# A change to a kernel

A Trainium2 kernel in raw Bass. Each change is traced through the code before it is run; then its result is given, and at the end why.

## The inputs

From the reference program:

~~~python
kernel_name = 'mk_gnn_ffn_d2_gnn_r16_11a3be'
~~~

The reference program's inputs, by name, type and shape:

~~~text
x: float32 [3125, 256]
src: int32 [53125]
dst: int32 [53125]
L0_gnn_Wq: float32 [256, 256]
L0_gnn_bq: float32 [256]
L0_gnn_Wk: float32 [256, 256]
L0_gnn_bk: float32 [256]
L0_gnn_Wv: float32 [256, 256]
L0_gnn_bv: float32 [256]
L0_gnn_Wp: float32 [256, 256]
L0_gnn_bp: float32 [256]
L0_gnn_ln_g: float32 [256]
L0_gnn_ln_b: float32 [256]
L0_gnn_W1: float32 [1024, 256]
L0_gnn_b1: float32 [1024]
L0_gnn_W2: float32 [256, 1024]
L0_gnn_b2: float32 [256]
L0_ffn_Wg: float32 [256, 8]
L0_ffn_bg: float32 [8]
L0_ffn_W1: float32 [8, 256, 1024]
L0_ffn_b1: float32 [8, 1024]
L0_ffn_W2: float32 [8, 1024, 256]
L0_ffn_b2: float32 [8, 256]
L1_gnn_W1: float32 [256, 512]
L1_gnn_a_src1: float32 [4, 128]
L1_gnn_a_dst1: float32 [4, 128]
L1_gnn_b1: float32 [512]
L1_gnn_W2: float32 [512, 512]
L1_gnn_a_src2: float32 [4, 128]
L1_gnn_a_dst2: float32 [4, 128]
L1_gnn_b2: float32 [512]
L1_gnn_W3: float32 [512, 256]
L1_gnn_a_src3: float32 [1, 256]
L1_gnn_a_dst3: float32 [1, 256]
L1_gnn_b3: float32 [256]
L1_gnn_M1: float32 [256, 256]
L1_gnn_mb1: float32 [256]
L1_gnn_M2: float32 [256, 128]
L1_gnn_mb2: float32 [128]
L1_gnn_M3: float32 [128, 256]
L1_gnn_mb3: float32 [256]
L1_ffn_Wr: float32 [256, 8]
L1_ffn_br: float32 [8]
L1_ffn_ln_g: float32 [8, 256]
L1_ffn_ln_b: float32 [8, 256]
L1_ffn_W1: float32 [8, 256, 1024]
L1_ffn_b1: float32 [8, 1024]
L1_ffn_W2: float32 [8, 1024, 256]
L1_ffn_b2: float32 [8, 256]
~~~

## The kernel

This version passes the check below. Parts that the changes do not touch are left out, as marked.

~~~python
from contextlib import ExitStack
import numpy as np
import concourse.bass as bass
from concourse import mybir
F32, BF16, I32, U32 = mybir.dt.float32, mybir.dt.bfloat16, mybir.dt.int32, mybir.dt.uint32
ALU = mybir.AluOpType
ACT = mybir.ActivationFunctionType
AX = mybir.AxisListType
P = 128
N, C, EDGES = 3125, 256, 53125
TILES = -(-N // P)
LAST = N - (TILES - 1) * P
PAIRS = -(-EDGES // (2 * P))
ITEMS = PAIRS + TILES - 1
SUBS = 2 * ITEMS
SUBP = -(-SUBS // P) * P
BLK = SUBP // P
GB = PAIRS // 2
NOWHERE = 4000
BIG = 1.0e30
HEADS0, HD0 = 8, 32
HID = 1024
# ... lines 23 to 28 stand in the diff
    def __init__(self, eng, sem):
        self.eng, self.sem, self.base, self.local, self.per, self.start, self.turns = eng, sem, 0, 0, None, 0, 0
    def loop(self, turns, per):
        self.start, self.per, self.turns = self.base + self.local, per, turns
        return self
    def at(self, t):
        self.base, self.local = self.start + t * self.per, 0
    def over(self):
        self.base, self.local = self.start + self.turns * self.per, 0
    def mark(self, ins):
        self.local += 1
        assert self.per is None or self.local <= self.per or isinstance(self.base, int), "chain"
        ins.then_inc(self.sem, 1)
# ... lines 42 to 52 left out
def free(t):
    return t + 1
def sweep(eng, n, step):
    with eng.Fori(0, n // 2) as i:
        step(2 * i, 0)
        step(2 * i + 1, 1)
    if n % 2:
        step(n - 1, 0)
def staggered(eng, n, steps, order=None, unrolled=False):
# ... lines 62 to 80 left out
def ringed(eng, n, ring, steps):
    assert n % ring == 0
    depth = len(steps) - 1
    steps = [s if s else (lambda t, r, i: None) for s in steps]
# ... lines 85 to 96 left out
class Kit:
    def __init__(self, nc, ctx, ins, out):
        self.nc, self.ctx, self.ins, self.out = nc, ctx, ins, out
        sb, dram = self.sb, self.dram
        self.ps = [ctx.enter_context(nc.psum_tensor(f"ps{i}", [P, 512], F32)) for i in range(8)]
        self.ident = sb("ident", [P, P], F32)
        self.ones = sb("ones", [P, P], F32)
        self.before = sb("before", [P, P], F32)
        self.iota_row = sb("iota_row", [P, 256], F32)
        self.iota_p = sb("iota_p", [P, 1], F32)
# ... lines 107 to 109 left out
        self.item_tile = sb("item_tile", [1, ITEMS + 8], I32)
        self.src_of = sb("src_of", [P, SUBP], I32)
# ... lines 112 to 114 left out
        self.dst_rows = dram("dst_rows", [SUBP, P], BF16)
        self.src_rows = dram("src_rows", [SUBP, P], BF16)
        self.key_rows = dram("key_rows", [SUBP + 1, P], F32)
        self.off_rows = dram("off_rows", [SUBP, P], F32)
# ... lines 119 to 126 stand in the diff
        return self.nc.dram_tensor(name, shape, dt, kind="Internal").ap()
class Phase:
    def __init__(self, k, name):
# ... lines 130 to 137 left out
    def sem(self, name):
        self.sems.append(self.k.nc.alloc_semaphore(name=f"{self.name}_{name}"))
        return self.sems[-1]
    def sb(self, name, shape, dt=F32):
        return self.ctx.enter_context(self.k.nc.sbuf_tensor(f"{self.name}_{name}", shape, dt))
    def block(self):
        return self.ctx.enter_context(self.k.nc.Block())
def wide(row):
    return row.rearrange("(a c) -> a c", a=1).to_broadcast([P, row.shape[0]])
def phase_constants(k, rstd, shift):
    nc = k.nc
    with Phase(k, "const") as ph:
        cleared, base, link = ph.sem("cleared"), ph.sem("base"), ph.sem("link")
        loaded = [ph.sem(f"loaded{g}") for g in range(TILES // 5)]
        m = Moments(k, ph, k.x, 1e-5, rstd, shift)
        block = ph.block()
        @block.gpsimd
        def _(pool):
            nc.gpsimd.memset(k.x[:, TILES - 1, :], 0.0).then_inc(cleared, 1)
            nc.gpsimd.iota(k.iota_row[:], pattern=[[1, 256]], base=0, channel_multiplier=0,
                           allow_small_or_imprecise_dtypes=True).then_inc(base, 1)
            nc.gpsimd.iota(k.iota_p[:], pattern=[[0, 1]], base=0, channel_multiplier=1,
                           allow_small_or_imprecise_dtypes=True).then_inc(base, 1)
        @block.vector
        def _(dve):
            v, c = nc.vector, Chain(dve, link)
            v.memset(k.ones[:], 1.0)
            v.memset(k.item_tile[:], 0)
            dve.wait_ge(base, 2)
            v.tensor_scalar(k.ident[:], k.iota_row[:, 0:P], k.iota_p[:, 0:1], None, ALU.is_equal)
            v.tensor_scalar(k.before[:], k.iota_row[:, 0:P], k.iota_p[:, 0:1], None, ALU.is_gt)
            for g in range(TILES // 5):
                dve.wait_ge(loaded[g], 32 if g == TILES // 5 - 1 else 16)
                m.tiles(v, c, 5 * g)
            m.finish(dve, v, c)
        @block.scalar
        def _(act):
            m.roots(act)
        @block.sync
        def _(sp):
            for g in range(TILES // 5):
                n = 5 if g < TILES // 5 - 1 else 4
                sp.dma_start(k.x[:, 5 * g:5 * g + n, :],
                             k.ins["x"][5 * g * P:(5 * g + n) * P, :].rearrange("(t p) c -> p t c", p=P)).then_inc(loaded[g], 16)
            sp.wait_ge(cleared, 1)
            sp.dma_start(k.x[0:LAST, TILES - 1, :], k.ins["x"][(TILES - 1) * P:N, :]).then_inc(loaded[-1], 16)
            sp.wait_ge(loaded[-1], 32)
def phase_items(k):
    nc = k.nc
    tail = EDGES - (PAIRS - 1) * 2 * P
    with Phase(k, "items") as ph:
# ... lines 189 to 199 left out
        hi_i = ph.sb("hi_i", [P, SUBP], I32)
# ... lines 201 to 206 left out
        fed, made, link, stored, rows_out = ph.sem("fed"), ph.sem("made"), ph.sem("link"), ph.sem("stored"), ph.sem("rows_out")
        block = ph.block()
        kb = [(0, P), (P, ITEMS - P)]
        @block.gpsimd
        def _(pool):
            nc.gpsimd.memset(dst_i[:], NOWHERE).then_inc(filled, 1)
            nc.gpsimd.memset(src_i[:], 0).then_inc(filled, 1)
            nc.gpsimd.iota(iota_k[:], pattern=[[1, ITEMS]], base=0, channel_multiplier=0,
                           allow_small_or_imprecise_dtypes=True).then_inc(iotas, 1)
            nc.gpsimd.iota(lim[:], pattern=[[P, TILES - 1]], base=P, channel_multiplier=0,
                           allow_small_or_imprecise_dtypes=True).then_inc(iotas, 1)
# ... lines 218 to 318 left out
    def tiles(self, v, c, t0):
        for j in range(5):
            c.mark(v.bn_stats(self.stats[:, j:j + 1, :], self.src[:, t0 + j:t0 + j + 1, 0:C]))
        c.wait()
        for j in range(5):
            c.mark(v.bn_aggr(self.both[:, t0 + j, :], self.stats[:, j, :]))
        c.wait()
# ... lines 326 to 338 left out
        link = ph.sem("link")
        block = ph.block()
# ... lines 341 to 359 left out
        def _(act):
            m.roots(act)
def phase_dense(k, name, kb, outs, stage, per_stage, evac, per_evac, loads=(), sb=(), stores=(), exps=None, evac_act=None, ahead=None):
    nc = k.nc
    with Phase(k, name) as ph:
        ph.buf = {n: ph.sb(n, shape, dt) for n, shape, dt in sb}
# ... lines 366 to 370 left out
        link_s, link_e, stored = ph.sem("link_s"), ph.sem("link_e"), ph.sem("stored")
        ph.capped, ph.exped, ph.summed, ph.divided = (ph.sem(s) for s in ("capped", "exped", "summed", "divided"))
        pst = [k.ps[0], k.ps[1]]
        pso = [[k.ps[2 + s * len(outs) + j] for j in range(len(outs))] for s in range(2)]
        block = ph.block()
        nload = 0
        @block.sync
        def _(sp):
            for dst, src in loads:
                sp.dma_start(ph.buf[dst][:] if isinstance(dst, str) else dst, src).then_inc(loaded, 16)
            for last, dst, src in stores:
                sp.wait_ge(taken, ready(last))
                if evac_act:
                    sp.wait_ge(act_taken, ready(last))
                sp.dma_start(dst, src).then_inc(stored, 16)
            if loads:
                sp.wait_ge(loaded, 16 * len(loads))
            if stores:
                sp.wait_ge(stored, 16 * len(stores))
# ... lines 390 to 430 left out
        def _(pe):
            pe.sem_inc(turned, 2)
            pe.sem_inc(made, 2)
            if loads:
                pe.wait_ge(loaded, 16 * len(loads))
            def turn_step(t, slot):
                pe.wait_ge(staged, ready(t))
                pe.wait_ge(copied, free(t))
                for b in range(kb):
                    mm = nc.tensor.transpose(pst[slot][:, b * P:(b + 1) * P], staged_tile[:, slot, b * P:(b + 1) * P],
                                             k.ident[:])
                mm.then_inc(turned, 1)
            def product_step(t, slot):
                pe.wait_ge(copied, ready(t))
                pe.wait_ge(taken, free(t))
                if evac_act:
                    pe.wait_ge(act_taken, free(t))
                for j, (w, width) in enumerate(outs):
                    wt = ph.buf[w] if isinstance(w, str) else w
                    for b in range(kb):
                        mm = nc.tensor.matmul(pso[slot][j][:, 0:width], turned_tile[:, slot, b * P:(b + 1) * P],
                                              wt[:, b, 0:width], start=(b == 0), stop=(b == kb - 1))
                mm.then_inc(made, 1)
            staggered(pe, TILES, [turn_step, product_step])
def weights(w):
    return w.rearrange("(b p) n -> p b n", p=P)
# ... lines 457 to 463 left out
def tile_stores(table, src, width):
    out = []
    for g in range(0, TILES, 5):
        out.append((g + 4, table[g * P:(g + 5) * P, 0:width].rearrange("(t p) c -> p t c", p=P), src[:, g:g + 5, 0:width]))
    return out
def phase_qkv(k, rstd, shift):
# ... lines 470 to 474 left out
    phase_dense(
        k, "qkv", 2, [("wq", C), ("wkv", 2 * C)], stage_normed(k, k.x, rstd, shift), 0, evac, 1,
        sb=[("wq", [P, 2, C], F32), ("wkv", [P, 2, 2 * C], F32), ("bq", [P, C], F32), ("bkv", [P, 2 * C], F32)],
        loads=[("wq", weights(a["L0_gnn_Wq"])), ("wkv", weights(a["L0_gnn_Wkv"])),
               ("bq", wide(a["L0_gnn_bq"])), ("bkv", wide(a["L0_gnn_bkv"]))],
        stores=tile_stores(k.kv_table, k.acc, 2 * C))
def load_batches(sp, used, credits, tables, row_in, between=lambda: None):
    def load(b, slot):
        for table, tile in tables:
            sp.dma_start(tile[:, slot, :], item_rows(table, 4 * b, 4)).then_inc(row_in[slot], 16)
    load(0, 0)
    load(1, 1)
    between()
    with sp.Fori(0, ITEMS // 8 - 1) as i:
        for slot in range(2):
            sp.wait_ge(used, i * 8 + (4 * slot + 4 + credits))
            load(2 * i + (2 + slot), slot)
def phase_attention_edges(k):
    nc = k.nc
    RING = 8
    S = 4
    W = C + HEADS0
    with Phase(k, "edges0") as ph:
        rows = ph.sb("rows", [P, RING, 2, 2 * C])
        index = ph.sb("index", [P, RING, 2], I32)
        dst_row = ph.sb("dst_row", [P, 2, 4 * 256], BF16)
        minus_p, one_col, warm = ph.sb("minus_p", [P, 1]), ph.sb("one_col", [P, 1]), ph.sb("warm", [P, 1])
        hot_t = ph.sb("hot_t", [P, S, 256])
        hot = ph.sb("hot", [P, S, 2 * P])
# ... lines 504 to 512 stand in the diff
        hot_t_made, q_made, multiplied, reduced, clipped, exped, hot_made, weighted, summed, added = (
            ph.sem(s) for s in ("hot_t_made", "q_made", "multiplied", "reduced", "clipped", "exped", "hot_made",
                                "weighted", "summed", "added"))
        link_a, link_h = ph.sem("link_a"), ph.sem("link_h")
        psq, pso = k.ps[0:S], k.ps[S:2 * S]
# ... lines 518 to 530 stand in the diff
                pool.wait_ge(indexed, t + 1)
                apart(ph, pool)
                for s in range(2):
                    nc.gpsimd.indirect_dma_start(rows[:, r, s, :], None, k.kv_table,
                                                 bass.IndirectOffsetOnAxis(ap=index[:, r, s:s + 1], axis=0)
                                                 ).then_inc(gathered[r], 16)
                if isinstance(t, int) and t == 1:
                    nc.gpsimd.memset(k.acc[:, :, 0:W], 0.0).then_inc(cleared, 1)
            for r in range(RING):
# ... lines 540 to 544 left out
        def _(act):
            act.sem_inc(hot_t_made, S)
            act.sem_inc(exped, S)
            act.sem_inc(hot_made, S)
            def one_hot_t(t, r, i):
                act.wait_ge(row_in[r // 4], (i + 1) * 16)
                act.wait_ge(q_made, free(t))
# ... lines 552 to 554 left out
                act.activation(hot_t[:, r % S, :], hot_t[:, r % S, :], ACT.Relu, bias=one_col[:, 0:1], scale=-1.0
                               ).then_inc(hot_t_made, 1)
            def exps(t, r, i):
                act.wait_ge(clipped, ready(t, S))
                act.wait_ge(summed, free(t))
                act.activation(out_rows[:, r % S, :, C:W], score[:, r % S, :].rearrange("p (s h) -> p s h", s=2),
                               ACT.Exp).then_inc(exped, 1)
            def one_hot(t, r, i):
                for s in range(2):
                    last = act.activation(hot[:, r % S, s * P:(s + 1) * P], k.iota_row[:, 0:P], ACT.Abs,
                                          bias=k.dst_in[:, bass.ds(2 * t + s, 1)], scale=-1.0)
                last.then_inc(link_h, 1)
                act.wait_ge(link_h, t + 1)
                act.activation(hot[:, r % S, :], hot[:, r % S, :], ACT.Relu, bias=one_col[:, 0:1], scale=-1.0
                               ).then_inc(hot_made, 1)
# ... lines 570 to 576 stand in the diff
        def _(pe):
            pe.sem_inc(q_made, S)
            pe.sem_inc(summed, S)
            def q_of_edges(t, r, i):
                n = pe.value_load(k.item_tile[0:1, bass.ds(t, 1)], min_val=0, max_val=TILES - 1)
                pe.wait_ge(hot_t_made, ready(t, S))
                pe.wait_ge(multiplied, free(t))
                for s in range(2):
                    mm = nc.tensor.matmul(psq[r % S][:, s * C:(s + 1) * C], hot_t[:, r % S, s * P:(s + 1) * P],
                                          row(k.h, n, 0, C), start=True, stop=True)
                mm.then_inc(q_made, 1)
            def sums(t, r, i):
                pe.wait_ge(weighted, ready(t, S))
                pe.wait_ge(exped, ready(t, S))
                pe.wait_ge(hot_made, ready(t, S))
                pe.wait_ge(added, free(t))
                for s in range(2):
                    mm = nc.tensor.matmul(pso[r % S][:, 0:W], hot[:, r % S, s * P:(s + 1) * P], out_rows[:, r % S, s, :],
                                          start=(s == 0), stop=(s == 1))
                mm.then_inc(summed, 1)
            ringed(pe, ITEMS, RING, [q_of_edges, None, None, None, None, sums])
        @block.vector
# ... lines 599 to 605 stand in the diff
            def stage_index(t, r):
                v.tensor_copy(index[:, r, :], k.src_of[:, bass.ds(2 * t, 2)]).then_inc(indexed, 1)
            def multiply(t, r, i):
                dve.wait_ge(gathered[r], (i + 1) * 32)
                dve.wait_ge(q_made, ready(t, S))
                dve.wait_ge(reduced, t + S - 1)
                v.tensor_tensor(prod[:, r % 2, :], psq[r % S][:, 0:2 * C], rows[:, r, :, 0:C], ALU.mult).then_inc(multiplied, 1)
            def reduce(t, r, i):
                dve.wait_ge(multiplied, ready(t, S))
                dve.wait_ge(exped, free(t))
# ... lines 616 to 620 left out
            def weigh(t, r, i):
                dve.wait_ge(summed, free(t))
                dve.wait_ge(exped, ready(t, S))
# ... lines 624 to 627 left out
            def add(t, r, i):
# ... lines 629 to 633 left out
                dve.wait_ge(added, t + S)
                v.tensor_tensor(row(k.acc, n, 0, W), row(k.acc, n, 0, W), pso[r % S][:, 0:W], ALU.add
                                ).then_inc(added, 1)
# ... lines 637 to 641 left out
def phase_attention_out(k, rstd, shift):
# ... lines 643 to 656 left out
    phase_dense(k, "proj", 2, [("wp", C)], stage, 2, evac, 2,
                sb=[("wp", [P, 2, C], F32), ("bp", [P, C], F32), ("den", [P, 2, HEADS0], F32), ("feat", [P, 2, C], F32)],
                loads=[("wp", weights(a["L0_gnn_Wp"])), ("bp", wide(a["L0_gnn_bp"]))])
class Ffn:
    def __init__(self, ph, sets):
        self.w1, self.w2 = ph.sb("w1", [P, sets, 2, HID]), ph.sb("w2", [P, sets, HID // P, C])
        self.b1 = ph.sb("b1", [P, EXPERTS, HID // P])
        self.rows, self.turned = ph.sb("rows", [P, 2, 2, C]), ph.sb("turned", [P, 2, 2, GROUP])
        self.hidden = ph.k.acc[:].rearrange("p t w -> p (t w)")[:, 0:2 * HID // P * GROUP].rearrange("p (s j n) -> p s j n", s=2, j=HID // P)
        self.rows_ready, self.turns, self.copies = ph.sem("rows_ready"), ph.sem("turns"), ph.sem("copies")
        self.ups, self.gelus, self.downs, self.taken = (ph.sem(s) for s in ("ups", "gelus", "downs", "taken"))
        self.rows_in, self.up_in, self.down_in = ([ph.sem(f"{n}{s}") for s in range(2)] for n in ("rows_in", "up_in", "down_in"))
# ... lines 669 to 671 left out
def ffn_tensor(k, f, pe, n, wait_rows, wait_up, wait_down, multi, first, tail=GROUP):
    nc = k.nc
    pst, psh, pso = [k.ps[0], k.ps[1]], k.ps[2:2 + BANKS], [k.ps[6], k.ps[7]]
    pe.sem_inc(f.turns, 2)
# ... lines 676 to 680 left out
    def turn(t, slot):
        wait_rows(pe, t, slot)
        pe.wait_ge(f.copies, free(t))
        for s in range(width(t) // P):
            for b in range(2):
                mm = nc.tensor.transpose(pst[slot][:, b * GROUP + s * P:b * GROUP + (s + 1) * P],
# ... lines 687 to 710 left out
    staggered(pe, n, [turn, up, down], unrolled=not multi)
def turned_copy(k, f, dve, n, of, tail=GROUP):
    v = k.nc.vector
    dve.sem_inc(f.copies, 2)
    def copy(t, slot):
# ... lines 716 to 718 left out
        ps = k.ps[slot]
# ... lines 720 to 724 left out
        else:
            last = v.tensor_copy(f.turned[:, slot, :, 0:m], ps[:, 0:2 * GROUP].rearrange("p (b n) -> p b n", b=2)[:, :, 0:m])
        last.then_inc(f.copies, 1)
    return copy
def ffn_scalar(k, f, act, n, expert, tail=GROUP, unrolled=False):
    act.sem_inc(f.gelus, BANKS)
    def gelu(t, slot):
        m = tail if isinstance(t, int) and t == n - 1 else GROUP
        e = expert(t)
        act.wait_ge(f.downs, free(t))
        for q in range(BANKS):
            act.wait_ge(f.ups, (t + 1) * BANKS + q + 1)
            for j in (2 * q, 2 * q + 1):
                last = act.activation(f.hidden[:, slot, j, 0:m], k.ps[2 + q][:, j % 2 * GROUP:j % 2 * GROUP + m],
                                      ACT.Gelu, bias=e(j))
            last.then_inc(f.gelus, 1)
# ... lines 741 to 746 left out
def phase_node_ffn(k, rstd, shift):
    nc, a = k.nc, k.ins
    groups, tail = -(-TILES // 2), P if TILES % 2 else GROUP
    with Phase(k, "ffn0") as ph:
        f = Ffn(ph, 1)
        part = ph.sb("part", [P, 2, 2, C])
        ln_g, ln_b, b2 = ph.sb("g", [P, 2]), ph.sb("b", [P, 2]), ph.sb("b2", [P, C])
        b1_rows = ph.sb("b1_rows", [HID // P, P])
        link = ph.sem("link")
        block = ph.block()
        loads = [(b1_rows[:], a["L0_gnn_b1"].rearrange("(j q) -> j q", q=P)),
# ... lines 758 to 763 left out
        def _(sp):
            for dst, src in loads:
                sp.dma_start(dst, src).then_inc(f.weights_in, 16)
            sp.wait_ge(f.weights_in, 16 * len(loads))
        @block.tensor
        def _(pe):
            def turn_biases():
                pe.wait_ge(f.weights_in, 16 * len(loads))
                nc.tensor.transpose(k.ps[7][:, 0:HID // P], b1_rows[:], k.ident[0:HID // P, 0:HID // P]).then_inc(f.biases_turned, 1)
                pe.wait_ge(f.biases_turned, 2)
            ffn_tensor(k, f, pe, groups, lambda e, t, s: e.wait_ge(f.rows_ready, ready(t)),
                       lambda e, t, s: None, lambda e, t, s: None, False, turn_biases, tail)
        @block.scalar
        def _(act):
            act.wait_ge(f.biases_turned, 1)
            act.copy(f.b1[:, 0, :], k.ps[7][:, 0:HID // P]).then_inc(f.biases_turned, 1)
            act.wait_ge(f.biases_turned, 2)
            ffn_scalar(k, f, act, groups, lambda t: lambda j: f.b1[:, 0, j:j + 1], tail, True)
        @block.vector
        def _(dve):
# ... lines 784 to 786 left out
            dve.wait_ge(f.weights_in, 16 * len(loads))
            c = Chain(dve, link).loop(groups, 2)
            def tiles(t):
                return tail // P if isinstance(t, int) and t == groups - 1 else 2
            def stage(t, slot):
                dve.wait_ge(f.turns, free(t))
                for s in range(tiles(t)):
                    last = v.tensor_scalar(f.rows[:, slot, s, :], row(k.h, 2 * t + s, 0, C), rstd[:, bass.ds(2 * t + s, 1)],
                                           shift[:, bass.ds(2 * t + s, 1)], ALU.mult, ALU.add)
                last.then_inc(f.rows_ready, 1)
# ... lines 797 to 807 left out
            staggered(dve, groups, [stage, turned_copy(k, f, dve, groups, of, tail), None, take], unrolled=True)
class Route:
    def __init__(self, k, ctx, name):
        def sb(n, shape, dt):
# ... lines 812 to 818 stand in the diff
    def stage(ph, t, slot, dst, c):
        for d in (row(k.h, t, 0, C), dst):
            last = nc.vector.tensor_scalar(d, row(k.x, t, 0, C), rstd[:, bass.ds(t, 1)], shift[:, bass.ds(t, 1)],
                                           ALU.mult, ALU.add)
        return last
    def evac(ph, t, slot, ps, c):
# ... lines 825 to 834 stand in the diff
        ix = ph.sb("ix", [P, TILES, EXPERTS], U32)
        which = ph.sb("which", [P, TILES, 2])
        both, incl, pos, tmp = (ph.sb(n, [P, TILES, EXPERTS]) for n in ("both", "incl", "pos", "tmp"))
        zero = ph.sb("zero", [P, TILES])
        real = ph.sb("real", [P, TILES])
        e2, r1 = ph.sb("e2", [P, TILES]), ph.sb("r1", [P, TILES])
# ... lines 841 to 849 stand in the diff
            act.wait_ge(diff, 1)
            act.activation(e2[:], r1[:], ACT.Exp).then_inc(exped, 1)
        @block.tensor
        def _(pe):
            pe.wait_ge(masked, 1)
# ... lines 855 to 860 stand in the diff
            v.memset(zero[:], 0.0).then_inc(zeroed, 1)
            for t in range(TILES):
                c.mark(v.max(mx[:, t, :], r.logits[:, t, :]))
            c.wait()
            for t in range(TILES):
                c.mark(v.max_index(ix[:, t, :], mx[:, t, :], r.logits[:, t, :]))
            c.wait()
            c(v.tensor_copy(which[:], ix[:, :, 0:2]))
            v.tensor_tensor(r1[:], mx[:, :, 1], mx[:, :, 0], ALU.subtract).then_inc(diff, 1)
# ... lines 870 to 876 left out
            dve.sem_inc(masked, 1)
            dve.wait_ge(exped, 1)
# ... lines 879 to 882 left out
            dve.wait_ge(counted, 1)
            total = k.ps[1][:, 0:TE].rearrange("p (t e) -> p t e", e=EXPERTS)
            inner = k.ps[0][:, 0:TE].rearrange("p (t e) -> p t e", e=EXPERTS)
            dve.wait_ge(zeroed, 1)
# ... lines 887 to 891 left out
            c(v.tensor_scalar(count[:], incl[:, TILES - 1, :], float(GROUP - 1), None, ALU.add))
            c(v.tensor_copy(count_i[:], count[:]))
            c(v.tensor_scalar(count_i[:], count_i[:], 8, None, ALU.arith_shift_right))
            c(v.tensor_copy(tiles_f[:], count_i[:]))
            c(v.tensor_tensor_scan(ends[:], tiles_f[:], zero[:, 0:EXPERTS], 0.0, ALU.add, ALU.add))
            c(v.tensor_tensor(count[:], ends[:], tiles_f[:], ALU.subtract))
            c(v.tensor_scalar(count[:], count[:], float(GROUP), None, ALU.mult))
            c(v.tensor_tensor(pos[:], pos[:], count[:].rearrange("p (a e) -> p a e", a=1).to_broadcast([P, TILES, EXPERTS]), ALU.add))
# ... lines 900 to 921 stand in the diff
    with Phase(k, name) as ph:
        f = Ffn(ph, 2)
        result = ph.sb("result", [P, 2, 2, C])
# ... lines 925 to 935 stand in the diff
            e.wait_ge(f.down_in[slot], (t // 2 + 1) * 16)
        def expert(eng, t):
            return eng.value_load(r.expert[0:1, bass.ds(t, 1)], min_val=0, max_val=EXPERTS - 1)
        @block.sync
        def _(sp):
            sp.dma_start(b1_rows[:], w["b1"].rearrange("e (j q) -> (e j) q", q=P)).then_inc(f.weights_in, 16)
# ... lines 942 to 953 stand in the diff
                sp.dma_start(f.w1[:, slot], w["W1"][bass.ds(n, 1)].rearrange("a (p b) n -> p (a b) n", b=2)).then_inc(f.up_in[slot], 16)
            def load_down(t, slot):
# ... lines 956 to 962 stand in the diff
                pe.wait_ge(f.weights_in, 16)
                nc.tensor.transpose(k.ps[7][:, 0:EXPERTS * HID // P], b1_rows[:],
                                    k.ident[0:EXPERTS * HID // P, 0:EXPERTS * HID // P]).then_inc(f.biases_turned, 1)
                pe.wait_ge(f.biases_turned, 2)
            ffn_tensor(k, f, pe, SLOTS_X, rows_there, up_there, down_there, True, turn_biases)
        @block.scalar
        def _(act):
            act.wait_ge(f.biases_turned, 1)
            act.copy(f.b1[:].rearrange("p e j -> p (e j)"), k.ps[7][:, 0:EXPERTS * HID // P]).then_inc(f.biases_turned, 1)
            act.wait_ge(f.biases_turned, 2)
            def bias(t):
                n = expert(act, t)
                return lambda j: f.b1[:, bass.ds(n, 1), j:j + 1].rearrange("p e j -> p (e j)")
            ffn_scalar(k, f, act, SLOTS_X, bias)
        @block.vector
        def _(dve):
            dve.sem_inc(f.taken, 2)
            dve.wait_ge(shared_in, 16 * shared)
            def affine(t):
                n = expert(dve, t)
                return (lambda b: scale[:, bass.ds(n, 1), b:b + 1].rearrange("p e b -> p (e b)"),
                        lambda b: offset[:, bass.ds(n, 1), b:b + 1].rearrange("p e b -> p (e b)"))
# ... lines 985 to 1053 stand in the diff
        phase_gate(k, name + "_gate", r, wg, bg, rstd, shift)
        phase_route(k, name + "_route", r)
        phase_experts(k, name + "_experts", r, prefix, norm)
        phase_combine(k, name + "_combine", r, rstd, shift, last)
class Spans:
    def __init__(self, k, ctx):
        def sb(n, shape):
            return ctx.enter_context(k.nc.sbuf_tensor(f"span_{n}", shape, BF16))
# ... lines 1062 to 1069 left out
def phase_spans(k, s, layers):
    nc = k.nc
    flat, at, parts = k.h[:].rearrange("p t c -> p (t c)"), 0, []
# ... lines 1073 to 1080 left out
    with Phase(k, "spans") as ph:
# ... lines 1082 to 1085 left out
        loaded, link, flagged, turned = ph.sem("loaded"), ph.sem("link"), ph.sem("flagged"), ph.sem("turned")
        w_loaded = ph.sem("w_loaded")
        block = ph.block()
        @block.sync
        def _(sp):
# ... lines 1091 to 1098 left out
            for w, vecs, _, wt, av in parts:
                sp.dma_start(wt, weights(w)).then_inc(w_loaded, 16)
                for i, vec in enumerate(vecs):
                    sp.dma_start(av[:, i, :], wide(vec.rearrange("h d -> (h d)"))).then_inc(w_loaded, 16)
# ... lines 1103 to 1148 left out
        def _(pe):
            pe.wait_ge(flagged, 1)
            for b in range(BLK):
                mm = nc.tensor.transpose(k.ps[0][:, b * P:(b + 1) * P], same[:, b, :], k.ident[:])
            mm.then_inc(turned, 1)
# ... lines 1154 to 1161 left out
        self.rows = buf["shared"][:, 0:ring * 2 * self.W].rearrange("p (r s w) -> p r s w", s=2, w=self.W)
# ... lines 1163 to 1170 left out
def phase_gat_dense(k, g, kb, w, wa, ahead, stage, sb, loads):
    nc = k.nc
    H, D = g.H, g.D
# ... lines 1174 to 1188 left out
    RING = 8
    HT = H * TILES
    with Phase(k, f"gat{g.n}_scores") as ph:
        rows = ph.sb("rows", [P, 2, 2, 4 * 256], BF16)
# ... lines 1193 to 1198 left out
        row_in = [ph.sem(f"row_in{s}") for s in range(2)]
        hots, chosen, made, masked, picks, dst_taken, cut, link = (
            ph.sem(s) for s in ("hots", "chosen", "made", "masked", "picks", "dst_taken", "cut", "link"))
        block = ph.block()
        bank, dst_bank = k.ps[0:4], k.ps[4:8]
        @block.sync
        def _(sp):
            load_batches(sp, hots, 4, [(k.src_rows, rows[:, 0]), (k.dst_rows, rows[:, 1])], row_in)
        @block.gpsimd
        def _(pool):
            pool.sem_inc(chosen, 4)
            pool.wait_ge(cut, 1)
            def choose(t, r, i):
                n = pool.value_load(k.item_tile[0:1, bass.ds(t, 1)], min_val=0, max_val=TILES - 1)
                pool.wait_ge(made, free(t))
                apart(ph, pool)
                nc.gpsimd.tensor_copy(of_item[:, r % 4, :, :],
                                      parts[:].rearrange("p c (h t) -> p c h t", t=TILES)[:, :, :, bass.ds(n, 1)]
                                      .rearrange("p c h a -> p c (h a)")).then_inc(chosen, 1)
            ringed(pool, ITEMS, RING, [choose])
# ... lines 1219 to 1240 left out
        def _(act):
            act.sem_inc(dst_taken, 4)
            def take(t, r, i):
                act.wait_ge(made, ready(t, 4))
                act.copy(g.of_dst[:, :, bass.ds(2 * t, 2)],
                         dst_bank[r % 4][:, 0:4 * H].rearrange("p (s h) -> p h s", s=2)).then_inc(dst_taken, 1)
            ringed(act, ITEMS, RING, [take])
# ... lines 1248 to 1288 left out
        turned, masked, scanned, ends_in, carried, cins, passed, back_out, taken, shifted, exped, link = (
            ph.sem(n) for n in ("turned", "masked", "scanned", "ends_in", "carried", "cins", "passed", "back_out", "taken",
                                "shifted", "exped", "link"))
        z = back[:].rearrange("p h b e -> p h (b e)")
        block = ph.block()
# ... lines 1294 to 1314 left out
        def _(pool):
            nc.gpsimd.memset(k.acc[:, :, 0:g.W + H + 1], 0.0)
        @block.scalar
        def _(act):
            act.wait_ge(shifted, 1)
            act.activation(g.of_src[:], z, ACT.Exp).then_inc(exped, 1)
# ... lines 1321 to 1373 left out
def phase_gat_edges(k, g):
    nc, H, D = k.nc, g.H, g.D
    S = 4
    RING = 2 * S if H == 1 else S
# ... lines 1378 to 1380 left out
    B = g.W - A + H + 1
    with Phase(k, f"gat{g.n}_edges") as ph:
        rows = [g.rows[:, r] for r in range(RING)]
# ... lines 1384 to 1386 left out
        gathered = [ph.sem(f"gathered{r}") for r in range(RING)]
        bare, weighed, scaled, summed, added = (ph.sem(n) for n in ("bare", "weighed", "scaled", "summed", "added"))
        psa, psb = k.ps[0:S], k.ps[S:2 * S]
        block = ph.block()
        @block.gpsimd
        def _(pool):
            with pool.Fori(0, ITEMS // RING) as i:
                for r in range(RING):
                    pool.wait_ge(indexed, i * RING + r + 1)
                    apart(ph, pool)
                    for s in range(2):
                        nc.gpsimd.indirect_dma_start(rows[r][:, s, :], None, g.table,
                                                     bass.IndirectOffsetOnAxis(ap=index[:, r, s:s + 1], axis=0)
                                                     ).then_inc(gathered[r], 16)
# ... lines 1401 to 1473 left out
        link, shifted, exped = ph.sem("link"), ph.sem("shifted"), ph.sem("exped")
        block = ph.block()
        @block.scalar
        def _(act):
            act.wait_ge(shifted, 1)
            act.activation(g.own[:], e, ACT.Exp).then_inc(exped, 1)
# ... lines 1480 to 1575 left out
        ahead, stage, sb, loads, kb = None, stage_normed(k, k.x, rstd, shift), [], [], C // P
# ... lines 1577 to 1628 left out
~~~

## The check

Each version is built for the chip and then run in the instruction-level simulator with its race detector on. The run must end, and the outputs must be finite and agree with the reference within bounds. A version can fail by a data race, a semaphore race, a deadlock, NaN or inf, wrong values, a read of memory that it has not written, or a refusal by the build. The simulator fills memory that was never written with NaN and refuses most reads of bytes that still belong to an earlier tile. The race detector takes semaphore waits and drains, with what follows from them, as order. Queue order serves between TensorE's matmuls and transposes, except in the row-tile case below; on another engine it does not order a compute instruction's write after an earlier compute instruction's read, whatever the distance. It also counts as data races, when nothing orders them, two engines on one PSUM bank and 32-partition quadrant, reads included; two matmuls from different row tiles of one tiling mode into one bank and quadrant; and two Pool instructions in which different Q7 cores both read or both write the same 16 partitions, the cores being counted from each operand's start partition. A wait on an engine's compute instruction covers its earlier compute instructions. Most reads of SBUF or PSUM bytes last written under another tensor's name are refused, padding included.

## Change 1, to the kernel above

~~~diff
--- before.py
+++ after.py
@@ -23,6 +23,8 @@
 EXPERTS = 8
 GROUP = 2 * P
 SLOTS_X = (2 * N + EXPERTS * (GROUP - 1)) // GROUP
+PICKS = 2 * TILES
+HALVES = SLOTS_X * GROUP // P
 TABW = 516
 ACCW = 524
 class Chain:
@@ -119,8 +121,8 @@
         self.kv_table = dram("kv_table", [TILES * P, 512], F32)
         self.h_table = dram("h_table", [TILES * P, TABW], F32)
         self.h_table3 = dram("h_table3", [TILES * P, 257], F32)
-        self.routed_in = dram("routed_in", [SLOTS_X * GROUP, C], F32)
-        self.routed_out = dram("routed_out", [SLOTS_X * GROUP, C], F32)
+        self.normed = dram("normed", [TILES * P, C], F32)
+        self.picked_out = dram("picked_out", [PICKS * P + SLOTS_X * GROUP, C], F32)
     def sb(self, name, shape, dt):
         return self.ctx.enter_context(self.nc.sbuf_tensor(name, shape, dt))
     def dram(self, name, shape, dt):
@@ -504,9 +506,6 @@
         prod = ph.sb("prod", [P, 2, 2 * C])
         score = ph.sb("score", [P, S, 2 * HEADS0])
         out_rows = ph.sb("out_rows", [P, S, 2, W])
-        per = 2
-        ZERO_DMAS = SLOTS_X * GROUP // (P * per)
-        zero, zero_in = ph.sb("zero", [P, per * C]), ph.sem("zero_in")
         cleared, consts, indexed = ph.sem("cleared"), ph.sem("consts"), ph.sem("indexed")
         gathered = [ph.sem(f"gathered{r}") for r in range(RING)]
         row_in = [ph.sem(f"row_in{s}") for s in range(2)]
@@ -518,13 +517,7 @@
         block = ph.block()
         @block.sync
         def _(sp):
-            def clear_routed():
-                sp.wait_ge(consts, 3)
-                for j in range(ZERO_DMAS):
-                    sp.dma_start(k.routed_in[j * P * per:(j + 1) * P * per, :].rearrange("(p r) c -> p (r c)", p=P),
-                                 zero[:]).then_inc(zero_in, 16)
-            load_batches(sp, hot_t_made, S, [(k.dst_rows, dst_row)], row_in, clear_routed)
-            sp.wait_ge(zero_in, 16 * ZERO_DMAS)
+            load_batches(sp, hot_t_made, S, [(k.dst_rows, dst_row)], row_in)
         @block.gpsimd
         def _(pool):
             def gather(t, r, i):
@@ -570,7 +563,7 @@
             def exps_and_one_hot(t, r, i):
                 exps(t, r, i)
                 one_hot(t, r, i)
-            act.wait_ge(consts, 3)
+            act.wait_ge(consts, 2)
             act.activation(warm[:], one_col[:], ACT.Exp)
             ringed(act, ITEMS, RING, [one_hot_t, None, None, None, exps_and_one_hot])
         @block.tensor
@@ -599,7 +592,6 @@
         def _(dve):
             v = nc.vector
             v.memset(one_col[:], 1.0).then_inc(consts, 1)
-            v.memset(zero[:], 0.0).then_inc(consts, 1)
             v.tensor_scalar(minus_p[:], k.iota_p[:], -1.0, None, ALU.mult).then_inc(consts, 1)
             for s in (multiplied, reduced, clipped, weighted, added):
                 dve.sem_inc(s, S)
@@ -812,7 +804,8 @@
             return ctx.enter_context(k.nc.sbuf_tensor(f"{name}_{n}", shape, dt))
         self.logits = sb("logits", [P, TILES, EXPERTS], F32)
         self.share = sb("share", [P, TILES, 2], F32)
-        self.place = sb("place", [P, TILES, 2], I32)
+        self.slot_in = sb("slot_in", [P, HALVES], I32)
+        self.slot_out = sb("slot_out", [P, HALVES], I32)
         self.expert = sb("expert", [P, 64], I32)
 def phase_gate(k, name, r, wg, bg, rstd, shift):
     nc = k.nc
@@ -825,10 +818,11 @@
         return nc.vector.tensor_tensor(row(r.logits, t, 0, EXPERTS), ps[0][:, 0:EXPERTS], ph.buf["bg"][:], ALU.add)
     phase_dense(k, name, 2, [("wg", EXPERTS)], stage, 0, evac, 0,
                 sb=[("wg", [P, 2, EXPERTS], F32), ("bg", [P, EXPERTS], F32)],
-                loads=[("wg", weights(wg)), ("bg", wide(bg))])
+                loads=[("wg", weights(wg)), ("bg", wide(bg))], stores=tile_stores(k.normed, k.h, C))
 def phase_route(k, name, r):
     nc = k.nc
     TE = TILES * EXPERTS
+    CHUNK = 10
     with Phase(k, name) as ph:
         hot = ph.sb("hot", [P, 2, TILES, EXPERTS])
         mx = ph.sb("mx", [P, TILES, EXPERTS])
@@ -841,9 +835,16 @@
         count, tiles_f, ends = (ph.sb(n, [P, EXPERTS]) for n in ("count", "tiles_f", "ends"))
         count_i = ph.sb("count_i", [P, EXPERTS], I32)
         placef = ph.sb("placef", [P, TILES, 2])
+        place, hi_i = ph.sb("place", [P, PICKS], I32), ph.sb("hi_i", [P, PICKS], I32)
+        hi, lo = ph.sb("hi", [P, PICKS]), ph.sb("lo", [P, PICKS])
+        hot_lo = ph.sb("hot_lo", [P, PICKS, P], BF16)
+        hot_hi = ph.sb("hot_hi", [P, 2, CHUNK, HALVES], BF16)
+        names = ph.sb("names", [P, PICKS, 2, HALVES], BF16)
+        node, pick, empty = (ph.sb(n, [P, HALVES]) for n in ("node", "pick", "empty"))
+        tile_i, tile_f = ph.sb("tile_i", [P, HALVES], I32), ph.sb("tile_f", [P, HALVES])
         of_tile = ph.sb("of_tile", [P, 2, 64])
-        link, diff, exped, masked, counted, placed = (ph.sem(s) for s in ("link", "diff", "exped", "masked", "counted", "placed"))
-        zeroed, scattered = ph.sem("zeroed"), ph.sem("scattered")
+        link, diff, exped, masked, counted, named, found = (ph.sem(s) for s in ("link", "diff", "exped", "masked", "counted", "named", "found"))
+        zeroed = ph.sem("zeroed")
         block = ph.block()
         @block.scalar
         def _(act):
@@ -855,6 +856,12 @@
             nc.tensor.matmul(k.ps[0][:, 0:TE], k.before[:], both[:].rearrange("p t e -> p (t e)"), start=True, stop=True)
             nc.tensor.matmul(k.ps[1][:, 0:TE], k.ones[:], both[:].rearrange("p t e -> p (t e)"),
                              start=True, stop=True).then_inc(counted, 1)
+            for g in range(PICKS // CHUNK):
+                pe.wait_ge(named, g + 1)
+                for i in range(g * CHUNK, (g + 1) * CHUNK):
+                    mm = nc.tensor.matmul(k.ps[2][:, 0:2 * HALVES], hot_lo[:, i, :], names[:, i].rearrange("p a h -> p (a h)"),
+                                          start=(i == 0), stop=(i == PICKS - 1))
+            mm.then_inc(found, 1)
         @block.vector
         def _(dve):
             v, c = nc.vector, Chain(dve, link)
@@ -900,22 +907,44 @@
             for j in range(2):
                 c(v.tensor_tensor(tmp[:], pos[:], hot[:, j], ALU.mult))
                 c(v.tensor_reduce(placef[:, :, j], tmp[:], AX.X, ALU.add))
-            c(v.tensor_copy(r.place[:], placef[:]))
-            dve.sem_inc(placed, 1)
+            c(v.tensor_scalar(placef[:], placef[:], 1.0, None, ALU.add))
+            c(v.tensor_tensor(placef[:], placef[:], real[:].rearrange("p (t a) -> p t a", a=1).to_broadcast([P, TILES, 2]), ALU.mult))
+            c(v.tensor_scalar(placef[:], placef[:], -1.0, None, ALU.add))
+            c(v.tensor_copy(place[:], placef[:].rearrange("p t j -> p (t j)")))
+            c(v.tensor_scalar(hi_i[:], place[:], 7, None, ALU.arith_shift_right))
+            c.mark(v.tensor_copy(hi[:], hi_i[:]))
+            c(v.tensor_scalar(place[:], place[:], 127, None, ALU.bitwise_and))
+            c(v.tensor_copy(lo[:], place[:]))
+            for g in range(PICKS // CHUNK):
+                cols = slice(g * CHUNK, (g + 1) * CHUNK)
+                c.mark(v.tensor_tensor(hot_lo[:, cols, :], k.iota_row[:, 0:P].rearrange("p (a n) -> p a n", a=1).to_broadcast([P, CHUNK, P]),
+                                       lo[:, cols].rearrange("p (i a) -> p i a", a=1).to_broadcast([P, CHUNK, P]), ALU.is_equal))
+                c(v.tensor_tensor(hot_hi[:, g % 2], k.iota_row[:, 0:HALVES].rearrange("p (a n) -> p a n", a=1).to_broadcast([P, CHUNK, HALVES]),
+                                  hi[:, cols].rearrange("p (i a) -> p i a", a=1).to_broadcast([P, CHUNK, HALVES]), ALU.is_equal))
+                v.tensor_scalar(names[:, cols, 0, :], hot_hi[:, g % 2], k.iota_p[:, 0:1], None, ALU.mult)
+                v.tensor_tensor(names[:, cols, 1, :], hot_hi[:, g % 2],
+                                k.iota_row[:, g * CHUNK + 1:(g + 1) * CHUNK + 1].rearrange("p (i a) -> p i a", a=1).to_broadcast([P, CHUNK, HALVES]),
+                                ALU.mult).then_inc(named, 1)
             c(v.tensor_scalar(of_tile[:, 0, :], k.iota_row[:, 0:64], ends[:, 0:1], None, ALU.is_ge))
             for e in range(1, EXPERTS - 1):
                 c(v.scalar_tensor_tensor(of_tile[:, e % 2, :], k.iota_row[:, 0:64], ends[:, e:e + 1], of_tile[:, (e - 1) % 2, :],
                                          ALU.is_ge, ALU.add))
             v.tensor_copy(r.expert[:], of_tile[:, (EXPERTS - 2) % 2, :])
-        @block.gpsimd
-        def _(pool):
-            pool.wait_ge(placed, 1)
-            for t in range(TILES):
-                m = P if t < TILES - 1 else LAST
-                for j in range(2):
-                    nc.gpsimd.indirect_dma_start(k.routed_in, bass.IndirectOffsetOnAxis(ap=r.place[0:m, t, j:j + 1], axis=0),
-                                                 k.h[0:m, t, 0:C], None).then_inc(scattered, 16)
-            pool.wait_ge(scattered, 16 * 2 * TILES)
+            dve.wait_ge(found, 1)
+            found_p, found_pick = k.ps[2][:, 0:HALVES], k.ps[2][:, HALVES:2 * HALVES]
+            c.mark(v.tensor_scalar(pick[:], found_pick, 1.0, 0.0, ALU.subtract, ALU.max))
+            c(v.tensor_scalar(empty[:], found_pick, 0.0, None, ALU.is_equal))
+            c.mark(v.scalar_tensor_tensor(node[:], pick[:], float(P), found_p, ALU.mult, ALU.add))
+            c(v.tensor_copy(tile_i[:], pick[:]))
+            c(v.tensor_scalar(tile_i[:], tile_i[:], 1, None, ALU.arith_shift_right))
+            c(v.tensor_copy(tile_f[:], tile_i[:]))
+            c(v.scalar_tensor_tensor(tile_f[:], tile_f[:], float(P), found_p, ALU.mult, ALU.add))
+            v.tensor_copy(r.slot_in[:], tile_f[:])
+            c(v.tensor_scalar(pick[:], k.iota_row[:, 0:HALVES], float(P), float(PICKS * P), ALU.mult, ALU.add))
+            c(v.tensor_scalar(pick[:], pick[:], k.iota_p[:, 0:1], None, ALU.add))
+            c(v.tensor_tensor(pick[:], pick[:], empty[:], ALU.mult))
+            c(v.tensor_tensor(node[:], node[:], pick[:], ALU.add))
+            v.tensor_copy(r.slot_out[:], node[:])
 def phase_experts(k, name, r, prefix, norm):
     nc, a = k.nc, k.ins
     w = {n: a[f"{prefix}_{n}"] for n in ("W1", "b1", "W2", "b2")}
@@ -925,11 +954,12 @@
         b1_rows = ph.sb("b1_rows", [EXPERTS * HID // P, P])
         b2 = ph.sb("b2", [P, EXPERTS, C])
         scale, offset = ph.sb("scale", [P, EXPERTS, 2]), ph.sb("offset", [P, EXPERTS, 2])
-        stored, drained, shared_in = ph.sem("stored"), ph.sem("drained"), ph.sem("shared_in")
+        drained = [ph.sem(f"drained{s}") for s in range(2)]
+        shared_in = ph.sem("shared_in")
         block = ph.block()
         shared = 3 if norm else 1
         def rows_there(e, t, slot):
-            e.wait_ge(f.rows_in[slot], (t // 2 + 1) * 16)
+            e.wait_ge(f.rows_in[slot], (t // 2 + 1) * 32)
         def up_there(e, t, slot):
             e.wait_ge(f.up_in[slot], (t // 2 + 1) * 16)
         def down_there(e, t, slot):
@@ -942,12 +972,7 @@
             if norm:
                 for tile, n_ in ((scale, "ln_g"), (offset, "ln_b")):
                     sp.dma_start(tile[:], a[f"{prefix}_{n_}"].rearrange("e (p b) -> p e b", b=2)).then_inc(shared_in, 16)
-            def load_rows(t, slot):
-                sp.wait_ge(f.turns, free(t))
-                sp.dma_start(f.rows[:, slot], k.routed_in[bass.ds(t * GROUP, GROUP), :].rearrange("(s p) c -> p s c", p=P)
-                             ).then_inc(f.rows_in[slot], 16)
-                if isinstance(t, int) and t == 1:
-                    sp.dma_start(b2[:], w["b2"].rearrange("(a e) c -> a e c", a=1).to_broadcast([P, EXPERTS, C])).then_inc(shared_in, 16)
+            sp.dma_start(b2[:], w["b2"].rearrange("(a e) c -> a e c", a=1).to_broadcast([P, EXPERTS, C])).then_inc(shared_in, 16)
             def load_up(t, slot):
                 n = expert(sp, t)
                 sp.wait_ge(f.ups, t * BANKS)
@@ -956,7 +981,7 @@
                 n = expert(sp, t)
                 sp.wait_ge(f.downs, free(t))
                 sp.dma_start(f.w2[:, slot], w["W2"][bass.ds(n, 1)].rearrange("a (j q) n -> q (a j) n", q=P)).then_inc(f.down_in[slot], 16)
-            staggered(sp, SLOTS_X, [load_rows, load_up, load_down])
+            staggered(sp, SLOTS_X, [load_up, load_down])
         @block.tensor
         def _(pe):
             def turn_biases():
@@ -985,69 +1010,76 @@
             def take(t, slot):
                 n = expert(dve, t)
                 dve.wait_ge(f.downs, ready(t))
-                dve.wait_ge(drained, free(t))
+                dve.wait_ge(drained[slot], t // 2 * 32)
                 nc.vector.tensor_tensor(result[:, slot], k.ps[6 + slot][:, 0:2 * C].rearrange("p (s c) -> p s c", c=C),
                                         b2[:, bass.ds(n, 1), :].to_broadcast([P, 2, C]), ALU.add).then_inc(f.taken, 1)
             staggered(dve, SLOTS_X, [turned_copy(k, f, dve, SLOTS_X, affine if norm else None), None, take])
         @block.gpsimd
         def _(pool):
-            pool.sem_inc(drained, 2)
-            def store(t, slot):
+            def gather(t, slot):
+                if t >= 2:
+                    pool.wait_ge(f.turns, free(t))
+                for s in range(2):
+                    nc.gpsimd.indirect_dma_start(f.rows[:, slot, s, :], None, k.normed,
+                                                 bass.IndirectOffsetOnAxis(ap=r.slot_in[:, 2 * t + s:2 * t + s + 1], axis=0)
+                                                 ).then_inc(f.rows_in[slot], 16)
+            def scatter(t, slot):
                 pool.wait_ge(f.taken, ready(t))
-                pool.dma_start(k.routed_out[bass.ds(t * GROUP, GROUP), :].rearrange("(s p) c -> p s c", p=P), result[:, slot]
-                               ).then_inc(stored, 16)
-                pool.wait_ge(stored, (t + 1) * 16)
-                pool.sem_inc(drained, 1)
-            sweep(pool, SLOTS_X, store)
+                for s in range(2):
+                    nc.gpsimd.indirect_dma_start(k.picked_out, bass.IndirectOffsetOnAxis(ap=r.slot_out[:, 2 * t + s:2 * t + s + 1], axis=0),
+                                                 result[:, slot, s, :], None).then_inc(drained[slot], 16)
+            staggered(pool, SLOTS_X, [gather, None, None, None, scatter], unrolled=True)
+            for slot in range(2):
+                pool.wait_ge(drained[slot], SLOTS_X // 2 * 32)
 def phase_combine(k, name, r, rstd, shift, last):
     nc = k.nc
-    RING = 8
+    GROUPS = TILES // 5
+    flat = k.h[:].rearrange("p t w -> p (t w)")
+    got = flat[:, 0:PICKS * C].rearrange("p (t j c) -> p t j c", j=2, c=C)
     with Phase(k, name) as ph:
-        got = ph.sb("got", [P, RING, C])
-        gathered = [ph.sem(f"gathered{i}") for i in range(RING)]
+        picked_in = [ph.sem(f"picked_in{g}") for g in range(GROUPS)]
         added, link, stored = ph.sem("added"), ph.sem("link"), ph.sem("stored")
         m = None if last else Moments(k, ph, k.x, 1e-5, rstd, shift)
         block = ph.block()
-        steps = [(t, j) for t in range(TILES) for j in range(2)]
-        @block.gpsimd
-        def _(pool):
-            for i, (t, j) in enumerate(steps):
-                m_ = P if t < TILES - 1 else LAST
-                if i >= RING:
-                    pool.wait_ge(added, i - RING + 1)
-                nc.gpsimd.indirect_dma_start(got[0:m_, i % RING, :], None, k.routed_out,
-                                             bass.IndirectOffsetOnAxis(ap=r.place[0:m_, t, j:j + 1], axis=0)
-                                             ).then_inc(gathered[i % RING], 16)
+        @block.sync
+        def _(sp):
+            for g in range(GROUPS):
+                for t in range(5 * g, 5 * g + 5):
+                    m_ = P if t < TILES - 1 else LAST
+                    sp.dma_start(got[0:m_, t], k.picked_out[2 * t * P:2 * (t + 1) * P, :].rearrange("(j p) c -> p j c", p=P)[0:m_]
+                                 ).then_inc(picked_in[g], 16)
+            for g in range(GROUPS):
+                sp.wait_ge(picked_in[g], 16 * 5)
+            if last:
+                for g in range(GROUPS):
+                    n = 5 if g < GROUPS - 1 else 4
+                    sp.wait_ge(added, 2 * (5 * g + n))
+                    sp.dma_start(k.out[5 * g * P:(5 * g + n) * P, :].rearrange("(t p) c -> p t c", p=P),
+                                 k.x[:, 5 * g:5 * g + n, :]).then_inc(stored, 16)
+                sp.wait_ge(added, 2 * TILES)
+                sp.dma_start(k.out[(TILES - 1) * P:N, :], k.x[0:LAST, TILES - 1, :]).then_inc(stored, 16)
+                sp.wait_ge(stored, 16 * (GROUPS + 1))
         @block.vector
         def _(dve):
             v, c = nc.vector, Chain(dve, link)
-            for i, (t, j) in enumerate(steps):
-                m_ = P if t < TILES - 1 else LAST
-                dve.wait_ge(gathered[i % RING], 16 * (i // RING + 1))
-                if i:
-                    dve.wait_ge(added, i)
-                v.scalar_tensor_tensor(k.x[0:m_, t, :], got[0:m_, i % RING, :], r.share[0:m_, t, j:j + 1], k.x[0:m_, t, :],
-                                       ALU.mult, ALU.add).then_inc(added, 1)
-                if m and t % 5 == 4 and j == 1:
-                    dve.wait_ge(added, i + 1)
-                    m.tiles(v, c, t - 4)
+            for g in range(GROUPS):
+                dve.wait_ge(picked_in[g], 16 * 5)
+                for j in range(2):
+                    if j or g:
+                        dve.wait_ge(added, 2 * 5 * g + 5 * j)
+                    for t in range(5 * g, 5 * g + 5):
+                        m_ = P if t < TILES - 1 else LAST
+                        v.scalar_tensor_tensor(k.x[0:m_, t, :], got[0:m_, t, j, :], r.share[0:m_, t, j:j + 1], k.x[0:m_, t, :],
+                                               ALU.mult, ALU.add).then_inc(added, 1)
+                if m:
+                    dve.wait_ge(added, 2 * 5 * (g + 1))
+                    m.tiles(v, c, 5 * g)
             if m:
                 m.finish(dve, v, c)
         @block.scalar
         def _(act):
             if m:
                 m.roots(act)
-        @block.sync
-        def _(sp):
-            if last:
-                for g in range(TILES // 5):
-                    n = 5 if g < TILES // 5 - 1 else 4
-                    sp.wait_ge(added, 2 * (5 * g + n))
-                    sp.dma_start(k.out[5 * g * P:(5 * g + n) * P, :].rearrange("(t p) c -> p t c", p=P),
-                                 k.x[:, 5 * g:5 * g + n, :]).then_inc(stored, 16)
-                sp.wait_ge(added, 2 * TILES)
-                sp.dma_start(k.out[(TILES - 1) * P:N, :], k.x[0:LAST, TILES - 1, :]).then_inc(stored, 16)
-                sp.wait_ge(stored, 16 * (TILES // 5 + 1))
 def routed_layer(k, name, prefix, wg, bg, norm, rstd, shift, last):
     with ExitStack() as ctx:
         r = Route(k, ctx, name)
~~~

### Trace

1. The diff in order.
   - Constants PICKS and HALVES are added.
   - DRAM `routed_in` and `routed_out` become `normed` and `picked_out`.
   - edges0 loses `zero`, `zero_in` and the clearing DMAs, and `consts` goes from 3 to 2.
   - Route holds `slot_in` and `slot_out` instead of `place`.
   - The gate stores `k.h` to `normed`.
   - Route inverts the placement by one-hot matmuls into `k.ps[2]`, with `named` and `found`. Its Pool scatter goes.
   - In experts, Pool gathers into `f.rows` and scatters `result`. `drained` becomes two semaphores and `rows_in` counts 32 per trip.
   - Combine loads `got`, a view of `k.h`, by sync DMAs with `picked_in`. The DVE order of additions becomes group, then j, then tile. The output stores move to the top.

2. Constants: TILES = 25, LAST = 53, PICKS = 50, SLOTS_X = 8290 // 256 = 32, HALVES = 64. `picked_out` has 6400 + 8192 = 14592 rows.

3. edges0: is any third increment still awaited? The vector block increments `consts` at `one_col` and `minus_p`, two in all, and the ScalarE wait asks for 2. The removed `sp.wait_ge(zero_in, ...)` guarded only the zeroing. Closed.

4. Gate stores: `tile_stores` gives `last = g + 4`, and the sync engine waits `taken >= ready(last)`. `k.h` row t is written by DVE in `stage`, before `evac` of the same t on DVE. A wait on a compute instruction covers its engine's earlier compute instructions, so the five rows are complete. The stage writes all 128 partitions, so `normed` is full, and `stored` is awaited at the end.

5. Route arithmetic: does a padding pick enter a slot? `(place+1)*real-1` gives -1, so hi is -1, which matches no column 0..63. A real place up to 8191 gives hi at most 63. Names carry p up to 127 and pick+1 up to 50, both exact in bf16. The matmul has fp32 output, 128 columns in one bank, with start at i = 0 and stop at i = 49. An empty slot gives pick 0 and p 0, so `slot_in` is 0 and `slot_out` is 6400 + 128h + p, unique and at most 14591. A full slot gives 128·pick + p and 128·(pick>>1) + p. Values and bounds hold.

6. Route ordering: is `hot_hi[:, g % 2]` overwritten at g+2 while the names operations of g still read it? The `c(...)` of g+1 waits on an instruction later than those readers, so they are covered. PE waits `named` 1..5, and each increment sits on the second names write, after the first. DVE reads `ps[2]` only after `found`. The later writes of `pick` and `node` follow `c` waits past their readers. The final unmarked copies are the last uses in the phase, with the next readers in another phase. No hole appears.

7. Experts, gather side. t = 0 and 1 go at once. At t = 2 Pool waits `turns >= 3`, which is the initial 2 plus turn(0). At t = 31 it needs 32, meaning 30 turns (tiles 0..29). PE waits 32, 32, 64, ... on the slot's own semaphore, and no later gather of that slot is issued before its turn has consumed the earlier pair. A full count is therefore required, as the Trainium skill's DMA page demands.

8. Experts, scatter side. `take(2)` waits `drained[0] >= 32`, both DMAs of scatter(0). `take(31)` waits 15·32 = 480 on slot 1. The final waits are 16·32 = 512. Can Pool block itself? At tick 4, gather(4) needs `turns >= 5`, turns 0..2, which need copy(0) and the first gathers. scatter(0) then needs take(0), which DVE runs with a wait of 0. take(2) needs scatter(0). At tick u, gather(u) depends on turn(u-2), and through the earlier PE ticks only on takes whose scatters are already issued. No cycle is seen.
   `b2` still increments `shared_in` once, so 16·3 or 16·1 is reached. `load_up` and `load_down` keep their waits.

9. Combine loads: `got` covers 12800 floats of a partition. The declaration of `k.h` is left out, so the width is not settled here. For tile t the source rows 2tP + jP + p match the scattered pick index 2t + j. Only m_ partitions are loaded and read, and every real pick has a written row. `picked_in[g]` is awaited at 80, the total of its five DMAs.

10. Combine additions: is each second addition ordered after the first? At g = 0, j = 1, the wait is `added >= 5`. At g = 2, j = 0 it is 20, and at j = 1 it is 25. The Moments read follows 10(g+1). This chain closes.

11. Output stores: the wait is `sp.wait_ge(added, 2 * (5 * g + n))`, carried over from the order in which each tile received both additions before the next tile.
   - g = 0, n = 5: the wait is 10, and the new order has done j = 0 (1..5) and j = 1 (6..10). Complete.
   - g = 2: the wait is 30, and group 2 ends at 30. Complete.
   - g = 4, n = 4: the wait is 2·24 = 48. After group 3 the count is 40. j = 0 of tiles 20..24 gives 41..45. j = 1 gives tile 20 → 46, 21 → 47, 22 → 48, 23 → 49, 24 → 50.
   
   The DMA at 48 reads `k.x[:, 20:24, :]`, tile 23 included, whose j = 1 addition is instruction 49.

12. Does something else hold that DMA? Before it stand only the `picked_in` waits and the waits for 10, 20, 30 and 40. DVE between 48 and 49 waits for nothing from the sync engine. The wait for `2 * TILES` comes after this DMA and guards only tile 24. So the DMA read of `k.x` tile 23 and the DVE write to it are unordered. The output could also miss the second expert share for 128 nodes, but the missing order is what the detector meets. The branch runs only where `last` is true. The call is among the left-out lines, yet these are the only stores into `k.out` printed.

13. Weighing: the placement, gather, scatter and semaphore counts close. Step 11 is an unordered pair that follows from the count itself on every schedule, in the last combine. The forecast is a data race on `k.x` tile 23 between the output DMA and the 49th addition. What stays uncertain is the hidden `last` call and the `k.h` width.

Verdict before the run: it fails with a data race (chance of passing: 6 in 100).

### Result

The version failed with a data race.

~~~text
RaceCondition: Single-core race (core 0)
READ(x) without proper synchronization with prior op WRITE(x) which is DVE instruction #11162, but this READ is only synchronized with DVE instructions through #11161. The current op is SDMA packets on HWDGE queue of SP (qSPDynamicHW) engines 0,1,2,3,4,5,6,7,8,9,10,11,12,13,14,15 (#699 on engine 0).
Prior Instruction I-16811 : DVE TensorScalarPtr out=[dt.float32@x_set+5888:[[6400, 128], [1, 256]]] in=[dt.float32@h_set+12032:[[12900, 128], [1, 256]], dt.float32@moe1_share_set+47:[[50, 128], [1, 1]], dt.float32@x_set+5888:[[6400, 128], [1, 256]]] op0=AluOpType.mult reverse0=False op1=AluOpType.add reverse1=False apply_transpose=False is_tensor_scalar_addr=False is_scalar_tensor_tensor=True is_tensor_tensor_scan=False negate_second_output=False  update:S[moe1_combine_added]++1
Current Instruction I-16743 :  SP DMACopy wait:S[moe1_combine_added]>=48 out=[dt.float32@out_x_set+655360:[[256, 128], [32768, 4], [1, 256]]] in=[dt.float32@x_set+5120:[[6400, 128], [256, 4], [1, 256]]] queue=qSPDynamicHW mode=Copy oob_is_err=True cce_op=AluOpType.bypass single_packet=False ant_dge_precooked=True  update:S[moe1_combine_stored]+=16
~~~

## Trying a fix

Step 11 found it. The message's `moe1_combine_added` >= 48 is the wait at g = 4, n = 4; offset 5888 = 23·256 is tile 23 of `k.x`, share column 47 is j = 1, and DVE #11162 is addition 49. Group 4 needs all 50 additions, since DVE finishes j = 0 of five tiles before j = 1.

~~~diff
--- before.py
+++ after.py
@@ -1054,5 +1054,5 @@
                 for g in range(GROUPS):
                     n = 5 if g < GROUPS - 1 else 4
-                    sp.wait_ge(added, 2 * (5 * g + n))
+                    sp.wait_ge(added, 2 * 5 * (g + 1))
                     sp.dma_start(k.out[5 * g * P:(5 * g + n) * P, :].rearrange("(t p) c -> p t c", p=P),
                                  k.x[:, 5 * g:5 * g + n, :]).then_inc(stored, 16)
~~~

The wait becomes 10, 20, 30, 40 and 50, so each output DMA follows both additions of every tile in its group; tile 23 is covered by 50. DVE reaches 50 without waiting for the sync engine, so no deadlock arises. The later wait for `2 * TILES` is also 50 and passes. The remaining risk is a second fault behind the first, chiefly wrong values, since the stop came in the last combine. Chance of passing: 91 in 100.

The patched version passed the check.

The run confirms that the wait of 50 closes the race, and the check met no second fault behind it; the patched version was not run on a chip. The patch cures the fault. "Group 4 needs all 50 additions" overstates it: the four-tile DMA reads tiles 20 to 23 and needs 49. "DVE reaches 50 without waiting for the sync engine" is not exact either: DVE waits for `picked_in`, which counts DMAs that the sync engine issues, but all of those are issued before its first wait for `added`, so there is still no deadlock. The wait of 50 gives up only the DMA's overlap with the 50th addition, and `sp.wait_ge(added, 2 * TILES)` now repeats the same count.

## Why change 1 failed

A wait for a count covers the additions up to that count in the order in which DVE issues them, by the check's rule that a wait on an engine's compute instruction covers its earlier compute instructions. Before the change `steps` ran tile by tile with both values of j, so `2 * (5 * g + n)` meant that every tile up to the last one read was complete.

The hazard is real on a chip. The Trainium skill's page "Trainium Architecture — The Big Picture" calls unsynchronized concurrent access to the same memory a real hazard, and nothing holds the DMA back until the 49th write lands. DMA start latency may hide it in many runs; not run.

The trace in hindsight. The forecast before the first run was right. Steps 11 and 12 decided it and hold: the first by its count, the second by showing that no other wait holds the DMA.

The result settles two doubts left by step 13. The message names `moe1_combine`, so the `last` branch did run. The `h_set` pitch is 12900 elements, so the 12800 of `got` in step 9 fit. The patched version passed, which agrees with the trace in finding no other fault in the placement, the gathers and the scatters.

To carry over. When a loop's order changes around a shared completion counter, recount every consumer's threshold against the new order. Give partial groups the most care, since equal totals at full groups hide a threshold that falls inside a pass.
